# Routing softmax denominators through the DRAM round trip of the attention output, and writing the column means to DRAM straight from SBUF

A Trainium2 kernel in Tile, reviewed for correctness before it was run.

## The reference

~~~python
import numpy as np
import jax
import jax.numpy as jnp
def _softmax(x, axis=-1):
    return jax.nn.softmax(x, axis=axis)
def _gelu(x):
    return jax.nn.gelu(x, approximate=True)
def _silu(x):
    return jax.nn.silu(x)
def _sigmoid(x):
    return jax.nn.sigmoid(x)
def _layernorm(x, axis=-1, eps=1e-5):
    m = jnp.mean(x, axis=axis, keepdims=True)
    v = jnp.var(x, axis=axis, keepdims=True)
    return (x - m) / jnp.sqrt(v + eps)
def _scatter_add(tgt, idx, src, axis=0):
    return tgt.at[idx].add(src)
def _segment_sum(src, seg, n):
    return jax.ops.segment_sum(src, seg, n)
kernel_name = 'mk_adj_resnorm_d2_adj_256_a046ff'
def setup_inputs(seed: int = 0):
    np.random.seed(seed)
    _w = jnp.asarray
    def _rec_inputs():
        import jax
        import jax.numpy as jnp
        _gk = jax.random.key(seed)
        x = -0.0003929 + 0.9999 * jax.random.normal(jax.random.fold_in(_gk, 1), (16, 1024, 256), jnp.float32)
        _w = (1.0 + jnp.arange(1024, dtype=jnp.float32)) ** -0.5
        _w = _w / _w.mean()
        _pij = jnp.clip(0.03125 * _w[:, None] * _w[None, :], 0.0, 1.0)
        _a = jax.random.uniform(jax.random.fold_in(_gk, 2), (1024, 1024)) < _pij
        _a = jnp.logical_or(_a, jnp.swapaxes(_a, -1, -2))
        _a = jnp.logical_or(_a, jnp.eye(1024, dtype=bool))
        _af = _a.astype(jnp.float32)
        _af = _af * jax.random.uniform(jax.random.fold_in(_gk, 3), (1024, 1024), jnp.float32, 0.05, 1)
        adj = _af
        return x, adj
    x, adj = _rec_inputs()
    def _L0_gnn_setup():
        import jax, jax.numpy as jnp
        import numpy as np
        EPS = 1e-05
        def _batchnorm(x, gamma, beta):
            mu = jnp.mean(x, axis=0)
            var = jnp.var(x, axis=0)
            return (x - mu) * jax.lax.rsqrt(var + EPS) * gamma + beta
        key = jax.random.key(seed)
        ks = jax.random.split(key, 4)
        b, n, d, h, o = (32, 2048, 256, 512, 256)
        features = jax.random.normal(ks[0], (b, n, d), dtype=jnp.float32)
        A = jax.random.uniform(ks[1], (n, n), dtype=jnp.float32)
        lim1 = float(np.sqrt(6.0 / (d + h)))
        W1 = jax.random.uniform(ks[2], (h, d), minval=-lim1, maxval=lim1, dtype=jnp.float32)
        b1 = jnp.zeros((h,), jnp.float32)
        lim2 = float(np.sqrt(6.0 / (h + o)))
        W2 = jax.random.uniform(ks[3], (o, h), minval=-lim2, maxval=lim2, dtype=jnp.float32)
        b2 = jnp.zeros((o,), jnp.float32)
        g1 = jnp.ones((h,), jnp.float32)
        be1 = jnp.zeros((h,), jnp.float32)
        g2 = jnp.ones((o,), jnp.float32)
        be2 = jnp.zeros((o,), jnp.float32)
        return {'features': features, 'A': A, 'W1': W1, 'b1': b1, 'g1': g1, 'be1': be1, 'W2': W2, 'b2': b2, 'g2': g2, 'be2': be2}
    _L0_gnn_all = _L0_gnn_setup()
    _L0_gnn_in = {k: v for k, v in _L0_gnn_all.items() if k in ('W1', 'b1', 'g1', 'be1', 'W2', 'b2', 'g2', 'be2', )}
    del _L0_gnn_all
    def _L1_gnn_setup():
        import jax, jax.numpy as jnp
        import numpy as np
        HEADS = 4
        key = jax.random.key(seed)
        k1, k2, k3 = jax.random.split(key, 3)
        B, N, C = (16, 1024, 256)
        x = jax.random.normal(k1, (B, N, C), dtype=jnp.float32)
        para = jnp.ones((1, C, 32, 32), dtype=jnp.float32)
        adj = jax.random.normal(k2, (N, N), dtype=jnp.float32)
        kv_w = jax.random.normal(k3, (C, 2 * C), dtype=jnp.float32) * 0.02
        return {'x': x, 'para': para, 'adj': adj, 'kv_w': kv_w}
    _L1_gnn_all = _L1_gnn_setup()
    _L1_gnn_in = {k: v for k, v in _L1_gnn_all.items() if k in ('para', 'kv_w', )}
    del _L1_gnn_all
    return {
        "x": x,
        "adj": adj,
        "L0_gnn_W1": _L0_gnn_in["W1"],
        "L0_gnn_b1": _L0_gnn_in["b1"],
        "L0_gnn_g1": _L0_gnn_in["g1"],
        "L0_gnn_be1": _L0_gnn_in["be1"],
        "L0_gnn_W2": _L0_gnn_in["W2"],
        "L0_gnn_b2": _L0_gnn_in["b2"],
        "L0_gnn_g2": _L0_gnn_in["g2"],
        "L0_gnn_be2": _L0_gnn_in["be2"],
        "L1_gnn_para": _L1_gnn_in["para"],
        "L1_gnn_kv_w": _L1_gnn_in["kv_w"],
    }
def reference(x, adj, L0_gnn_W1, L0_gnn_b1, L0_gnn_g1, L0_gnn_be1, L0_gnn_W2, L0_gnn_b2, L0_gnn_g2, L0_gnn_be2, L1_gnn_para, L1_gnn_kv_w):
    import jax
    import jax.numpy as jnp
    def _L0_gnn_ref(features, A, W1, b1, g1, be1, W2, b2, g2, be2):
        import jax, jax.numpy as jnp
        import numpy as np
        EPS = 1e-05
        def _batchnorm(x, gamma, beta):
            mu = jnp.mean(x, axis=0)
            var = jnp.var(x, axis=0)
            return (x - mu) * jax.lax.rsqrt(var + EPS) * gamma + beta
        b, n, d = features.shape
        A_norm = A + jnp.eye(n, dtype=A.dtype)
        deg = jnp.sum(A_norm, axis=0) + jnp.sum(A_norm, axis=1) - jnp.diagonal(A_norm)
        dinv = jax.lax.rsqrt(deg)
        A_hat = A_norm * dinv[:, None] * dinv[None, :]
        agg = jnp.einsum('nm,bmd->bnd', A_hat, features)
        x = agg.reshape(-1, d)
        h = jax.nn.relu(_batchnorm(x @ W1.T + b1, g1, be1))
        out = h @ W2.T + b2
        out = _batchnorm(out, g2, be2)
        return out.reshape(b, n, -1)
    def _L1_gnn_ref(x, para, adj, kv_w):
        import jax, jax.numpy as jnp
        import numpy as np
        HEADS = 4
        B, N, C = x.shape
        h = HEADS
        hd = C // h
        fea = jnp.transpose(x, (0, 2, 1))
        c_adj = jnp.mean(fea, axis=1)
        diff = c_adj[:, None, :] - c_adj[:, :, None]
        A = jnp.abs(jnp.abs(jax.nn.sigmoid(diff) - 0.5) - 0.5) * 2.0
        A_s = (A + jnp.transpose(A, (0, 2, 1))) * 0.5
        Wg = adj[None, :, :] * A_s
        g = jnp.einsum('bcn,bnm->bcm', fea, Wg)
        g = jax.nn.relu(g * para.reshape(1, C, N))
        q = jnp.transpose(g, (0, 2, 1)).reshape(B, N, h, hd).transpose(0, 2, 1, 3)
        kv = (x @ kv_w).reshape(B, N, 2, h, hd).transpose(2, 0, 3, 1, 4)
        k, v = (kv[0], kv[1])
        scale = (1.0 + 1e-06) / (np.sqrt(hd) + 1e-06)
        attn = jax.nn.softmax(jnp.einsum('bhnd,bhmd->bhnm', q, k) * scale, axis=-1)
        out = jnp.einsum('bhnm,bhmd->bhnd', attn, v)
        return out.transpose(0, 2, 1, 3).reshape(B, N, C)
    x = _layernorm(x + _L0_gnn_ref(x, adj, L0_gnn_W1, L0_gnn_b1, L0_gnn_g1, L0_gnn_be1, L0_gnn_W2, L0_gnn_b2, L0_gnn_g2, L0_gnn_be2), axis=-1)
    x = _layernorm(x + _L1_gnn_ref(x, L1_gnn_para, adj, L1_gnn_kv_w), axis=-1)
    return x
~~~

## The kernel before

This version passed the check below.

Parts that the change does not touch are left out, as marked.

~~~python
from contextlib import ExitStack
import concourse.bass as bass
import concourse.tile as tile
from concourse import mybir
from concourse.bass import ts
from concourse.masks import make_identity
from concourse._compat import with_exitstack
F32 = mybir.dt.float32
AF = mybir.ActivationFunctionType
OP = mybir.AluOpType
AX = mybir.AxisListType
PSUM = bass.MemoryType.PSUM
DRAM = bass.MemoryType.DRAM
P = 128
EPS = 1e-5
HEADS = 4
@with_exitstack
def gnn_norm_attention_kernel(
    ctx: ExitStack,
    tc: tile.TileContext,
    x: bass.AP,
    adj: bass.AP,
# ... lines 23 to 33 left out
):
    nc = tc.nc
    B, N, C = x.shape
    H = W1.shape[0]
    NT = N // P
    CT = C // P
    HT = H // P
    FB = 512
    NH = N // FB
    HD = C // HEADS
    scale = (1.0 + 1e-6) / (HD**0.5 + 1e-6)
    const = ctx.enter_context(tc.tile_pool(name="const", bufs=1))
    dram = ctx.enter_context(tc.tile_pool(name="dram", bufs=1, space=DRAM))
    ctx.enter_context(tc.manual_schedule())
    ident = const.tile([P, P], F32, name="ident")
    make_identity(nc, ident)
    ones = const.tile([P, 1], F32, name="ones")
    nc.vector.memset(ones, 1.0)
    mhalf = const.tile([P, NT], F32, name="mhalf")
# ... lines 53 to 59 left out
    def load_vec(src, n, name):
        t = const.tile([P, n], F32, name=name)
        with nc.allow_non_contiguous_dma(reason="a few hundred numbers"):
            nc.sync.dma_start(t, src.rearrange("(c p) -> p c", p=P))
        return t
    yT_all = dram.tile([B, NT, C, P], F32, name="yT")
    y_chunk = [[yT_all[b][:, ts(c, P), :].rearrange("i p n -> p i n") for c in range(CT)] for b in range(B)]
    Q = 32
    NQ = P // Q
    y_blk = [yT_all[b].rearrange("i (d e) (q n) -> q e (i d) n", e=Q, q=NQ) for b in range(B)]
    o_dram = {(b, h): dram.tile([NT // NH, C, P], F32, name=f"o{b}_{h}") for b in range(B) for h in range(NH)}
    x1_dram = {
        (b, j): dram.tile([CT, 2 * P, P], F32, name=f"x1_{b}_{j}") for b in range(2, B) for j in range(NT // 2)
    }
    st2_dram = dram.tile([2, C], F32, name="st2_d")
    c_dram = [dram.tile([NT, P], F32, name=f"crow_d{b}") for b in range(B)]
    AR = 4
    LDP = 2
    s2 = const.tile([P, CT], F32, name="s2")
    t2 = const.tile([P, CT], F32, name="t2")
    def seven(product, u, v, out, done=lambda i, j: None):
        nc.scalar.copy(u, product(1))
        yield
        nc.vector.tensor_add(out[0][0], product(2), u)
# ... lines 84 to 100 left out
    with ExitStack() as l0:
        w0 = l0.enter_context(tc.tile_pool(name="w0", bufs=1))
        hp = l0.enter_context(tc.tile_pool(name="hp", bufs=9))
        W1T = w0.tile([P, CT, H], F32, name="W1T")
        W2T = w0.tile([P, HT, C], F32, name="W2T")
        st1 = w0.tile([P, HT, B * NH, 6], F32, name="st1")
        units = [(b, h) for b in range(B) for h in range(NH)]
        KEEP = 4
        h_dram = [dram.tile([P, HT, FB], F32, name=f"h{u}") for u in range(len(units) - KEEP)]
        hT = {}
        st2 = w0.tile([P, CT, B * NH, 6], F32, name="st2")
        aggT = []
        def bn_moments(st, c, name):
            mv = w0.tile([P, 2], F32, name=f"mv_{name}{c}")
            nc.vector.bn_aggr(mv, st[:, c].rearrange("p k s -> p (k s)"))
            rs = w0.tile([P, 1], F32, name=f"rs_{name}{c}")
            rsqrt(rs, mv[:, 1:2], EPS)
            return mv, rs
        def bn_affine(mv, rs, c, g, be, bias, s, t, name):
            col = slice(c, c + 1)
            mu = w0.tile([P, 1], F32, name=f"mu_{name}{c}")
# ... lines 122 to 125 left out
        s1 = w0.tile([P, HT], F32, name="s1")
        t1 = w0.tile([P, HT], F32, name="t1")
        with ExitStack() as ph1:
            ahp = ph1.enter_context(tc.tile_pool(name="ahp", bufs=1))
            xp = ph1.enter_context(tc.tile_pool(name="xp", bufs=2))
            tmp = ph1.enter_context(tc.tile_pool(name="tmp", bufs=1))
            aggp = ph1.enter_context(tc.tile_pool(name="aggp", bufs=2))
            ps = ph1.enter_context(tc.tile_pool(name="ps1", bufs=4, space=PSUM))
            adj_r = adj.rearrange("(c p) m -> p c m", p=P)
            A = []
            for i in range(0, NT, 2):
                t = hp.tile([P, 2, N], F32, tag="h", name=f"A{i}")
                nc.sync.dma_start(t, adj_r[:, i : i + 2, :])
                A += [t[:, 0, :], t[:, 1, :]]
            xts = {}
            def load_x(b):
                if b < B:
                    xts[b] = xp.tile([P, NT, C], F32, tag="x", name=f"x{b}")
                    nc.sync.dma_start(xts[b], x[b].rearrange("(c p) d -> p c d", p=P))
            wn = xp.tile([P, HT * C + CT * H], F32, tag="x", name="wn")
            w1n = wn[:, : HT * C].rearrange("p (c d) -> p c d", c=HT)
            w2n = wn[:, HT * C :].rearrange("p (c d) -> p c d", c=CT)
            nc.sync.dma_start(w1n, W1.rearrange("(c p) d -> p c d", p=P))
            nc.sync.dma_start(w2n, W2.rearrange("(c p) d -> p c d", p=P))
            load_x(0)
            load_x(1)
            b1t, g1t, be1t = (load_vec(v, HT, n) for v, n in ((b1, "b1t"), (g1, "g1t"), (be1, "be1t")))
            b2t, g2t, be2t = (load_vec(v, CT, n) for v, n in ((b2, "b2t"), (g2, "g2t"), (be2, "be2t")))
            AhT = ahp.tile([P, NT, N], F32, name="AhT")
            KB = FB // P
            row = w0.tile([P, NT], F32, name="row")
            col = w0.tile([P, NH, NT], F32, name="col")
            diag = w0.tile([P, NT], F32, name="diag")
            scr = w0.tile([P, P], F32, name="scr")
            junk = aggp.tile([P, CT, N], F32, tag="agg", name="junk")
            for h in range(NH):
                rows = range(h * KB, (h + 1) * KB)
                for i in rows:
                    blk = A[i][:, ts(i, P)]
                    nc.vector.tensor_add(blk, blk, ident)
                    nc.vector.scalar_tensor_tensor(
                        scr, blk, 1.0, ident, op0=OP.mult, op1=OP.mult, accum_out=diag[:, i : i + 1]
                    )
                    if i % 2:
                        nc.vector.tensor_reduce(row[:, i : i + 1], A[i], AX.X, OP.add)
                    else:
                        nc.scalar.activation(junk[:, 0, :], A[i], AF.Copy, accum_out=row[:, i : i + 1])
                for j in range(NT):
                    p = ps.tile([P, FB], F32, tag="ah"[j % 2], name="pat")
                    for k, i in enumerate(rows):
                        nc.tensor.transpose(p[:, ts(k, P)], A[i][:, ts(j, P)], ident)
                    dst, acc = AhT[:, j, ts(h, FB)], col[:, h, j : j + 1]
                    if j % 2:
                        nc.vector.tensor_scalar(dst, p, 1.0, 0.0, op0=OP.mult, op1=OP.add, accum_out=acc)
                    else:
                        nc.scalar.activation(dst, p, AF.Copy, accum_out=acc)
            deg = w0.tile([P, NT], F32, name="deg")
# ... lines 183 to 185 left out
            dinv = w0.tile([P, NT], F32, name="dinv")
            rsqrt(dinv, deg, 0.0)
            def scale_half(h):
                p = ps.tile([P, FB], F32, tag="h", name="pdr")
# ... lines 190 to 195 left out
            for c in range(HT):
                p = ps.tile([P, FB], F32, tag="a", name="pw1")
# ... lines 198 to 200 left out
            for c in range(CT):
                p = ps.tile([P, FB], F32, tag="a", name="pw2")
# ... lines 203 to 207 left out
            KN = NT // 2
            bq = [[AhT[:, i * KN : (i + 1) * KN, ts(h, FB)] for h in range(NH)] for i in range(2)]
            T = ahp.tile([P, 3, KN, FB], F32, name="T")
# ... lines 211 to 219 left out
            def sums_x(b):
                if b < B:
                    (x00, x01), (x10, x11) = blocks_x(b)
                    t = xp.tile([P, 3, KN, P], F32, tag="s", name=f"sx{b}")
# ... lines 224 to 228 left out
            def aggregate(b):
                g = aggp.tile([P, CT, N], F32, tag="agg", name=f"agg{b}")
                aggT.append(g)
                out_q = [[g[:, c, ts(h, FB)] for h in range(NH)] for c in range(CT)]
                if b == 0:
                    for h in range(NH):
                        for c in range(CT):
                            p = ps.tile([P, FB], F32, tag="a", name="pa")
# ... lines 237 to 247 left out
                else:
# ... lines 249 to 252 left out
                    def product(n):
                        p = ps.tile([P, FB], F32, tag="a", name="pa")
# ... lines 255 to 257 left out
                    u, v = (tmp.tile([P, FB], F32, tag=n, name=f"{n}{b}") for n in "uv")
                    yield from seven(product, u, v, out_q)
                load_x(b + 2)
            HH = H // 2
            wq = [[W1T[:, j, ts(i, HH)] for j in range(CT)] for i in range(2)]
            SW = w0.tile([P, 4, HH], F32, name="SW")
# ... lines 264 to 268 left out
            def hidden_blocks(b):
# ... lines 270 to 273 left out
                for u in unit:
                    hT[u] = hp.tile([P, HT, FB], F32, tag="h", name=f"hT{u}")
                nc.gpsimd.tensor_sub(b01, b11, b01)
                def half(f):
                    def product(n):
                        p = ps.tile([P, FB], F32, tag="h", name="ph")
# ... lines 280 to 284 left out
                    u, v = (tmp.tile([P, FB], F32, tag=f"{n}{f}", name=f"{n}{f}_{b}") for n in "uv")
# ... lines 286 to 301 left out
            def hidden(b, h, f):
                p = ps.tile([P, FB], F32, tag="h", name="ph")
# ... lines 304 to 322 left out
            for f in range(HT):
                for h in range(NH):
                    u = (B - 1) * NH + h
                    if f == 0:
                        hT[u] = hp.tile([P, HT, FB], F32, tag="h", name=f"hT{u}")
# ... lines 328 to 331 left out
        right = lambda name, bufs: ctx.enter_context(tc.tile_pool(name=name, bufs=bufs, side="right"))
# ... lines 333 to 335 left out
        RD = keep.tile([P, B * NT + 1, HEADS], F32, name="RD")
        ones32 = keep.tile([P, 32], F32, name="ones32")
        stq = keep.tile([P, 2, C // Q], F32, name="stq")
        nc.gpsimd.memset(ones32, 1.0)
        kvw = keep.tile([P, CT, 2 * C], F32, name="kvw")
        para_sb = keep.tile([P, CT, N], F32, name="para_sb")
# ... lines 342 to 344 left out
        def load_adj():
            n = len(adjs)
            if n < B * NT:
                t = adjp.tile([P, N], F32, tag="adj", name=f"adj{n}")
# ... lines 349 to 357 left out
        def load(b, j):
            shape = [P, CT, 2 * P] if b == 0 else [P, 2, C]
            yts[b, j] = ldp.tile(shape, F32, tag="yt", name=f"yt{b}_{j}")
            xrs[b, j] = ldp.tile([P, 2, C], F32, tag="xr", name=f"xr{b}_{j}")
# ... lines 362 to 375 left out
        with ExitStack() as ph2:
            yp = ph2.enter_context(tc.tile_pool(name="yp", bufs=3))
            tmp = ph2.enter_context(tc.tile_pool(name="tmp2", bufs=2))
            ps = ph2.enter_context(tc.tile_pool(name="ps2", bufs=8, space=PSUM, reuse_waits="tile"))
            KF = HT // 2
            wq = [[W2T[:, j * KF : (j + 1) * KF, ts(i, P)] for j in range(2)] for i in range(CT)]
            SV = tmp.tile([P, 4, KF, P], F32, tag="SV", bufs=1, name="SV")
# ... lines 383 to 387 left out
            KB_ = KEEP // NH
            pairs = [list(range(B - KB_, B))] + [[b, b + 1] for b in range(0, B - KB_, 2)]
            def fetch(u):
                hT[u] = hp.tile([P, HT, FB], F32, tag="h", name=f"hL{u}")
# ... lines 392 to 398 left out
            def second(b, lead, final):
# ... lines 400 to 403 left out
                ys = [yp.tile([P, CT, FB], F32, tag="y", bufs=4, name=f"y{u}") for u in unit]
                def product(n):
                    p = ps.tile([P, FB], F32, tag="a", name="po")
# ... lines 407 to 416 left out
                u, v = (tmp.tile([P, FB], F32, tag=n, name=f"{n}2_{b}") for n in "uv")
# ... lines 418 to 439 left out
            for k, pair in enumerate(pairs):
# ... lines 441 to 444 left out
                if not ahead:
                    for j in range(LDP):
                        load(0, j)
                    for j in range(LDP, NT // 2):
                        t = accp.tile([P, 2, FB], F32, tag="acc", name=f"first{j}")
                        yts[0, j] = t[:, 0, :].rearrange("p (c n) -> p c n", c=CT)
                        xrs[0, j] = t[:, 1, :].rearrange("p (a c) -> p a c", a=2)
                        fetch_rows(0, j)
                gens = [second(b, k == 0, not ahead and b == pair[-1]) for b in pair]
                for n in range(7):
                    for g in gens:
                        next(g)
                    if 2 <= n and ahead:
                        first(ahead.pop(0))
    NP = HEADS // 2
    den_lo, den_hi = 1e-20, 1e30
    def ln_stats(sm, r, name):
        n = r.shape[1]
        mv = sm.tile([P, n, 2], F32, tag="mv", name=f"mv_{name}")
        for a in range(n):
            st = sm.tile([P, 6], F32, tag="st", bufs=2, name=f"st_{name}_{a}")
            nc.vector.bn_stats(st, r[:, a, :])
            nc.vector.bn_aggr(mv[:, a, :], st)
        rs = sm.tile([P, n], F32, tag="rs", name=f"rs_{name}")
# ... lines 469 to 472 left out
    def fast():
      with ExitStack() as fx:
        pool = lambda name, bufs, **k: fx.enter_context(tc.tile_pool(name=name, bufs=bufs, **k))
        x1p = pool("x1p", 12)
        x1Tp = pool("x1Tp", 1)
        crp = pool("crp", 1)
# ... lines 479 to 482 left out
        ep = pool("ep", 6)
        otp = pool("otp", 3)
        sm = pool("sm", 10)
        rp = pool("rp", 4)
        ps_s = pool("ps_s", 2, space=PSUM)
        ps_t = pool("ps_t", 4, space=PSUM)
        x1s, x1Ts, css, crows, mvs, wgs = {}, {}, {}, {}, {}, {}
        kTs, qTs, vs, S, E, ACC, O, OT, DT = {}, {}, {}, {}, {}, {}, {}, {}, {}
        pg, hcs = {}, {}
        def bn2(b, j):
# ... lines 493 to 495 left out
        def constants_q():
            with nc.allow_non_contiguous_dma(reason="a few hundred numbers"):
                for k, t in enumerate((s2, t2)):
                    nc.sync.dma_start(st2_dram[k].rearrange("(k p) -> p k", p=P), t)
                for q in range(NQ):
                    nc.sync.dma_start(
                        stq[q * Q : (q + 1) * Q], st2_dram.rearrange("s (d e) -> e s d", e=Q)
                    )
        def bn2_q(b, j):
            y = yts[b, j].rearrange("p a (d n) -> p a d n", n=Q)
            for k, op in enumerate((OP.mult, OP.add)):
                sc = stq[:, k, :].unsqueeze(1).unsqueeze(3).to_broadcast([P, 2, C // Q, Q])
                nc.gpsimd.tensor_tensor(y, y, sc, op)
        def rows(b, j):
            x1s[b, j] = x1p.tile([P, 2, C], F32, tag="x1", name=f"x1_{b}_{j}")
            nc.vector.transpose(x1s[b, j].rearrange("p a c -> p (a c)"), yts[b, j].rearrange("p a c -> p (a c)"))
            nc.vector.tensor_add(x1s[b, j], x1s[b, j], xrs[b, j])
        def begin(b):
            x1Ts[b] = x1Tp.tile([P, CT, N], F32, tag="x1T", name=f"x1T_{b}")
            css[b] = sm.tile([P, NT], F32, tag="cs", bufs=2, name=f"cs_{b}")
        def ln1_a(b, j):
            if b == 0:
                p = ps_t.tile([P, 2, C], F32, tag="t", name="py")
                for a in range(2):
                    for c in range(CT):
                        nc.tensor.transpose(p[:, a, ts(c, P)], yts[b, j][:, c, ts(a, P)], ident)
                x1s[b, j] = x1p.tile([P, 2, C], F32, tag="x1", name=f"x1_{b}_{j}")
                nc.vector.tensor_add(x1s[b, j], p, xrs[b, j])
            mv, rs = ln_stats(sm, x1s[b, j], f"a{b}_{j}")
            nm = sm.tile([P, 2], F32, tag="nm", name=f"nm_a{b}_{j}")
# ... lines 526 to 530 left out
        def ln1_b(b, j):
            nm, rs = mvs.pop((b, j))
            for a in range(2):
                r = x1s[b, j][:, a, :]
                i = 2 * j + a
                nc.scalar.activation(
                    r, r, AF.Identity, bias=nm[:, a : a + 1], scale=rs[:, a : a + 1], accum_out=css[b][:, i : i + 1]
                )
        XB = {}
        def put_x1(b, j):
            for c in range(CT):
                nc.sync.dma_start(
                    x1_dram[b, j][c].rearrange("(a p) f -> p a f", p=P), x1s[b, j][:, :, ts(c, P)]
                )
        def get_x1(b, j):
            t = XB[b, j] = ldp.tile([P, CT * 2 * P], F32, tag="yt", name=f"xb{b}_{j}")
            blk = x1_dram[b, j].rearrange("c (m n) (q f) -> q n (c m) f", n=Q, q=NQ)
            for q in range(NQ):
                nc.sync.dma_start(
                    t[q * Q : (q + 1) * Q].rearrange("p (m f) -> p m f", f=Q), blk[q]
                )
        def x1_v(b, j):
            nc.vector.transpose(x1Ts[b][:, :, ts(j, 2 * P)], XB.pop((b, j)).rearrange("p (c n) -> p c n", c=CT))
        def x1_t(b, j):
            p = ps_t.tile([P, CT, 2 * P], F32, tag="t", name="px")
            for a in range(2):
                for c in range(CT):
                    nc.tensor.transpose(p[:, c, ts(a, P)], x1s[b, j][:, a, ts(c, P)], ident)
            nc.vector.tensor_copy(x1Ts[b][:, :, ts(j, 2 * P)], p)
        def means(b):
            nc.vector.tensor_scalar_mul(css[b], css[b], 1.0 / C)
            hcs[b] = sm.tile([P, NT], F32, tag="hcs", bufs=2, name=f"hcs_{b}")
            nc.vector.tensor_scalar_mul(hcs[b], css[b], 0.5)
        def crow(b):
            crows[b] = crp.tile([P, N], F32, tag="crow", name=f"crow_{b}")
            if b == 0:
                for h in range(NH):
                    p = ps_t.tile([P, FB], F32, tag="t", name="pc")
                    for k in range(FB // P):
                        j = h * (FB // P) + k
                        nc.tensor.transpose(p[:, ts(k, P)], css[b][:, j : j + 1].to_broadcast([P, P]), ident)
                    nc.scalar.copy(crows[b][:, ts(h, FB)], p)
                return
            p = ps_t.tile([P, FB], F32, tag="t", name="pc")
            nc.tensor.transpose(p[:NT, :P], css[b], ident)
            t = crows[b][:NT, :P]
            nc.scalar.copy(t, p[:NT, :P])
            nc.sync.dma_start(c_dram[b], t)
            nc.sync.dma_start(crows[b], c_dram[b].rearrange("j p -> (j p)").partition_broadcast(P))
        SIGNED = 5
        def wg_a(b, i):
            t = wgp.tile([P, N], F32, tag="wg", name=f"wg_{b}_{i}")
            wgs[b, i] = t
            if i < SIGNED:
                nc.scalar.activation(t, crows[b], AF.Tanh, bias=hcs[b][:, i : i + 1], scale=-0.5)
            else:
                nc.scalar.activation(t, crows[b], AF.Abs, bias=css[b][:, i : i + 1], scale=-1.0)
                nc.scalar.activation(t, t, AF.Tanh, scale=-0.5)
        def wg_b(b, i):
# ... lines 590 to 595 left out
        def gate(b, i):
            wg_a(b, i)
            for k in range(i - 2, i + 1) if i == NT - 1 else (i - 2,):
                if k >= 0:
                    wg_b(b, k)
        def keys(b, c, h):
            if h == 0:
                kTs[b, c] = kp.tile([P, N], F32, tag="kT", name=f"kT_{b}_{c}")
            p = ps_t.tile([P, FB], F32, tag="t", name="pk")
            for k in range(CT):
                nc.tensor.matmul(
                    p, kvw[:, k, ts(c, P)], x1Ts[b][:, k, ts(h, FB)], start=(k == 0), stop=(k == CT - 1)
                )
            (nc.vector.tensor_copy if b == 0 else nc.scalar.copy)(kTs[b, c][:, ts(h, FB)], p)
        def values(b, j):
            if j == 0:
                vs[b] = vp.tile([P, NT, C], F32, tag="v", name=f"v_{b}")
            p = ps_t.tile([P, FB], F32, tag="t", name="pv")
            for a in range(2):
                for k in range(CT):
# ... lines 616 to 621 left out
                    )
            nc.scalar.copy(vs[b][:, j : j + 2, :], p.rearrange("p (a c) -> p a c", a=2))
        def graph(b, m):
            h, c, k = m // (CT * NT), m // NT % CT, m % NT
            if k == 0:
                pg[b] = ps_t.tile([P, FB], F32, tag="t", name="pg")
# ... lines 628 to 632 left out
        def queries(b, c, h, p):
            qs = qTs[b, c, h] = qp.tile([P, FB], F32, tag="qT", name=f"qT_{b}_{c}_{h}")
            nc.vector.tensor_mul(qs, p, para_sb[:, c, ts(h, FB)])
            nc.vector.tensor_scalar(qs, qs, 0.0, scale, op0=OP.max, op1=OP.mult)
        def step(g):
            b, s = divmod(g, NS)
            hf, pair, cp = s // (NP * NT // 2), s // (NT // 2) % NP, s % (NT // 2)
            return b, hf, pair, cp
        def scores(g):
            b, hf, pair, cp = step(g)
            for a in range(2):
                cb = 2 * cp + a
                t = ps_s.tile([P, 2, FB], F32, tag="s", name=f"s{g}_{a}")
                for r in range(2):
                    for h in range(2):
                        nc.tensor.matmul(
                            t[r * HD : (r + 1) * HD, h, :],
                            kTs[b, pair][h * HD : (h + 1) * HD, ts(2 * cb + r, HD)],
                            qTs[b, pair, hf][h * HD : (h + 1) * HD, :],
                            start=True,
                            stop=True,
                        )
                S[g, a] = t
        def exps(g):
            for a in range(2):
                E[g, a] = ep.tile([P, 2, FB], F32, tag="e", name=f"e{g}_{a}")
                nc.scalar.activation(E[g, a], S.pop((g, a)), AF.Exp)
        def sums(g):
            b, hf, pair, cp = step(g)
            if cp == 0:
                ACC[b, hf, pair] = accp.tile([P, 2, FB], F32, tag="acc", name=f"acc{g}")
                nc.vector.tensor_add(ACC[b, hf, pair], E[g, 0], E[g, 1])
            else:
                for a in range(2):
                    nc.vector.tensor_add(ACC[b, hf, pair], ACC[b, hf, pair], E[g, a])
        def by_pe(b, hf):
            return b == B - 1 and hf == NH - 1
        def attend(g):
            b, hf, pair, cp = step(g)
            if cp == 0:
                O[b, hf, pair] = [ps_t.tile([P, FB], F32, tag="t", name=f"o{g}_{r}") for r in range(2)]
            for a in range(2):
                cb = 2 * cp + a
                for r in range(2):
                    for h in range(2):
                        nc.tensor.matmul(
                            O[b, hf, pair][r][h * HD : (h + 1) * HD, :],
                            vs[b][r * HD : (r + 1) * HD, cb, pair * P + h * HD : pair * P + (h + 1) * HD],
                            E[g, a][r * HD : (r + 1) * HD, h, :],
                            start=(cb == 0),
                            stop=(cb == NT - 1),
                        )
                E.pop((g, a))
            if cp == NT // 2 - 1:
                t = otp.tile([P, FB], F32, tag=f"ot{pair}", bufs=1, name=f"ot{g}")
                o = O.pop((b, hf, pair))
                nc.scalar.copy(t, o[0])
                nc.vector.tensor_add(t, o[1], t)
                if by_pe(b, hf):
                    OT[b, hf, pair] = t
                else:
                    nc.sync.dma_start(
                        o_dram[b, hf][:, ts(pair, P), :].rearrange("i p n -> p i n"),
                        t.rearrange("p (i n) -> p i n", n=P),
                    )
        def dens(b, hf):
            p = ps_t.tile([P, FB], F32, tag="t", name="pd")
            for pair in range(NP):
                acc = ACC.pop((b, hf, pair))
                for h in range(2):
                    k = 32 * (2 * pair + h)
                    nc.tensor.matmul(p[k : k + 32, :], ones32, acc[:, h, :], start=True, stop=True)
            DT[b, hf] = otp.tile([P, FB], F32, tag="dt", bufs=1, name=f"dt{b}_{hf}")
            nc.scalar.copy(DT[b, hf], p)
        R = {}
        KB = FB // P
        def recips(b, hf):
            p = ps_t.tile([P, KB, P], F32, tag="t", name="pr")
            for k in range(KB):
                nc.tensor.transpose(p[:, k, :], DT[b, hf][:, ts(k, P)], ident)
            i = b * NT + hf * KB
            nc.vector.reciprocal(
                RD[:, i : i + KB, :], p.rearrange("p k (h r) -> p k h r", r=32)[:, :, :, 0]
            )
        OB = {}
        def back(b, j):
            hf, k = divmod(2 * j, KB)
            p = OB[b, j] = ps_t.tile([P, 2, C], F32, tag="t", name="pf")
            for a in range(2):
                for pair in range(NP):
                    nc.tensor.transpose(p[:, a, ts(pair, P)], OT[b, hf, pair][:, ts(k + a, P)], ident)
        def fetch_o(b, j):
            hf, k = divmod(2 * j, KB)
            t = OB[b, j] = otp.tile([P, 2, C], F32, tag="ob", bufs=2, name=f"ob{b}_{j}")
            blk = o_dram[b, hf].rearrange("i (d e) (q n) -> q e (i d) n", e=Q, q=NQ)
            for q in range(NQ):
                nc.sync.dma_start(
                    t[q * Q : (q + 1) * Q].rearrange("p a (d n) -> p (a d) n", n=Q),
                    blk[q][:, ts(k // 2, 2 * C // Q), :],
                )
        def finish_a(b, j):
            hf, k = divmod(2 * j, KB)
            pool_r = (rp, "r") if b < B - 1 else (x1p, "x1")
            r = pool_r[0].tile([P, 2, C], F32, tag=pool_r[1], name=f"r_{b}_{j}")
            if by_pe(b, hf):
                p = OB.pop((b, j))
            else:
                p = r
                nc.vector.transpose(
                    r.rearrange("p a c -> p (a c)"), OB.pop((b, j)).rearrange("p a c -> p (a c)")
                )
            rd = RD[:, b * NT + 2 * j : b * NT + 2 * j + 2, :].rearrange("p a h -> p (a h)")
            nc.vector.tensor_mul(
                r.rearrange("p a (h d) -> p (a h) d", h=HEADS),
                p.rearrange("p a (h d) -> p (a h) d", h=HEADS),
                rd.unsqueeze(2).to_broadcast([P, 2 * HEADS, HD]),
            )
            nc.vector.tensor_add(r, r, x1s.pop((b, j)))
            mv, rs = ln_stats(sm, r, f"z{b}_{j}")
            nm = sm.tile([P, 2], F32, tag="nm", name=f"nm_{b}_{j}")
# ... lines 753 to 757 left out
        def finish_b(b, j):
            r, rs, nm = R.pop((b, j))
            for a in range(2):
                nc.scalar.activation(
                    r[:, a, :], r[:, a, :], AF.Identity, bias=nm[:, a : a + 1], scale=rs[:, a : a + 1]
                )
            nc.sync.dma_start(out[b, ts(j, 2 * P), :].rearrange("(a p) c -> p a c", p=P), r)
        last = (B - 1) * NT
        def range_so_far():
            flat = RD[:, :last, :].rearrange("p a h -> p (a h)")
            for k, op in enumerate((OP.max, OP.max, OP.min, OP.min)):
                if k % 2 == 0:
                    nc.vector.tensor_reduce(RD[:, B * NT, k : k + 1], flat, AX.X, op)
                else:
                    nc.vector.tensor_copy(RD[:, B * NT, k : k + 1], RD[:, B * NT, k - 1 : k])
        badi = []
        def range_all():
            flat = RD[:, last:, :].rearrange("p a h -> p (a h)")
            mm = sm.tile([P, 4], F32, tag="mm", bufs=1, name="mm")
            nc.vector.tensor_reduce(mm[:, 0:1], flat, AX.X, OP.max)
# ... lines 778 to 780 left out
            pf = ps_t.tile([P, FB], F32, tag="t", name="pflag")
            nc.tensor.matmul(pf[:1, :2], ones, mm[:, 2:4], start=True, stop=True)
            bad = sm.tile([1, 2], F32, tag="bad", bufs=1, name="bad")
            nc.vector.tensor_scalar(bad, pf[:1, :2], -1.0, float(P), op0=OP.mult, op1=OP.add)
            badi.append(keep.tile([1, 1], mybir.dt.int32, name="badi"))
            nc.vector.tensor_add(badi[0], bad[:, 0:1], bad[:, 1:2])
        NS = NT // 2 * NP * NH
        NC = NS // 2
        NK = NT // 2
        at, between = {}, {}
        def put(w, t, f, *a):
            at.setdefault(w * NC + t, []).append((f, a))
        WG = (3, 3, 2)
        KV = (2, 3, 3)
        QG = (4, 6, 5, 5, 6, 6)
        for b in range(B):
            for hf in range(NH):
                t = (hf + 1) * (NC // NH)
                put(b, t, dens, b, hf)
                put(b, t, recips, b, hf)
                for k in range(KB // 2):
                    j = hf * (KB // 2) + k
                    if b * NH + hf < B * NH - 3:
                        t_f, t_a, t_b = (t + 1, t + 2 + k, t + 6 + k) if hf == 0 else (t + 1, t + 4 + k, t + 6 + k)
                    elif not by_pe(b, hf):
                        t_f, t_a, t_b = t, t + 2 * k, t + 2 + 2 * k if b < B - 1 else (t + 2, NC + 1)[k]
                    else:
                        t_f, t_a, t_b = t, t + 1 + k, t + 2 + k
                    put(b, t_f, back if by_pe(b, hf) else fetch_o, b, j)
                    if t_a == t:
                        between[(b * NC + t) * 2 + NK // 2] = [(finish_a, (b, j))]
                    else:
                        put(b, t_a, finish_a, b, j)
                    put(b, t_b, finish_b, b, j)
            if b == 0:
                continue
            if b > 1:
                put(b - 2, 2, begin, b)
                for j in range(NT // 2):
                    put(b - 2, j, load, b, j)
                    put(b - 2, j + 1, bn2_q, b, j)
                    put(b - 2, j + 2, rows, b, j)
                    put(b - 2, j + 2, ln1_a, b, j)
                    put(b - 2, j + 3, ln1_b, b, j)
                    put(b - 2, j + 3, put_x1, b, j)
                    put(b - 2, 5 + j // 2 * 2, get_x1, b, j)
                    put(b - 2, min(6 + j, NC), x1_v, b, j)
                put(b - 2, NC - 2, means, b)
                put(b - 2, NC - 1, crow, b)
            i = 0
            for t, n in enumerate(WG):
                for i in range(i, i + n):
                    put(b - 1, t, gate, b, i)
                i += 1
            kv = [(keys, (b, c, h)) for h in range(NH) for c in range(CT)]
            kv += [(values, (b, j)) for j in range(0, NT, 2)]
            for t, n in enumerate(KV):
                for _ in range(n):
                    f, a = kv.pop(0)
                    put(b - 1, t, f, *a)
            m = 0
            for t, n in enumerate(QG):
                for m in range(m, m + n):
                    put(b - 1, NC - len(QG) + t, graph, b, m)
                m += 1
        put(B - 1, 4, range_so_far)
        put(B - 1, NC + 2, range_all)
        nsteps = B * NS
        order = (dens, recips, x1_t, finish_a, fetch_o, finish_b, x1_v, rows, ln1_a, ln1_b, put_x1, get_x1, means, load, crow)
        rank = {f: k for k, f in enumerate(order)}
        short = (dens, recips, x1_t, back)
        def is_short(fa):
            f, a = fa
# ... lines 854 to 862 left out
        def arrange(pieces):
# ... lines 864 to 866 left out
            first += [fa for fa in pieces if fa[0] is bn2_q]
            alone = [fa for fa in pieces if fa[0] in (dens, back, recips, crow)]
            few = [fa for fa in pieces if fa not in first + gates + many + alone]
            few.sort(key=lambda fa: rank.get(fa[0], len(rank)))
            few_pe = [fa for fa in few if is_short(fa)]
            order = spread(many, few_pe) if len(many) < len(few_pe) else spread(few_pe, many)
            if few_pe and many and order[0][0] in long:
                order.remove(few_pe[0])
                order.insert(0, few_pe[0])
            for fa in few:
                if not is_short(fa):
                    at_ = 0
                    for k, o in enumerate(order):
# ... lines 880 to 882 left out
            if any(fa[0] is graph for fa in many):
                order = gates + order
            else:
                order = spread(order, gates)
            for fs, k in (((dens, back), 1), ((recips,), 2)):
                k = ([n for n, fa in enumerate(order) if fa[0] in long] + [len(order)] * 3)[k]
                order[k:k] = [fa for fa in alone if fa[0] in fs]
# ... lines 890 to 894 left out
        def graph0(k):
            if k == 0:
                PG0.extend(ps_s.tile([P, 2, FB], F32, tag="s", name=f"pg0_{h}") for h in range(NH))
# ... lines 898 to 996 left out
    def general(b):
      with ExitStack() as gx:
        one = gx.enter_context(tc.tile_pool(name="one", bufs=1))
        two = gx.enter_context(tc.tile_pool(name="two", bufs=2))
        sm = gx.enter_context(tc.tile_pool(name="smg", bufs=2))
        ps_s = gx.enter_context(tc.tile_pool(name="gs", bufs=1, space=PSUM))
        ps_t = gx.enter_context(tc.tile_pool(name="gt", bufs=2, space=PSUM))
        ps_o = gx.enter_context(tc.tile_pool(name="go", bufs=1, space=PSUM))
        yt = one.tile([P, CT, N], F32, name="g_yt")
# ... lines 1006 to 1010 left out
        x1 = one.tile([P, NT, C], F32, name="g_x1")
        nc.sync.dma_start(x1, x[bass.ds(b, 1)].rearrange("o (c p) d -> p (o c) d", p=P))
        x1T = one.tile([P, CT, N], F32, name="g_x1T")
        cs = one.tile([P, NT], F32, name="g_cs")
# ... lines 1015 to 1018 left out
        for j in range(NT):
            r = x1[:, j, :]
            p = ps_t.tile([P, FB], F32, tag="t", name="g_py")
# ... lines 1022 to 1026 left out
            p = ps_t.tile([P, FB], F32, tag="t", name="g_px")
# ... lines 1028 to 1031 left out
        crow = one.tile([P, N], F32, name="g_crow")
        for j in range(NT):
            p = ps_t.tile([P, FB], F32, tag="t", name="g_pc")
            nc.tensor.transpose(p[:, :P], cs[:, j : j + 1].to_broadcast([P, P]), ident)
            nc.scalar.copy(crow[:, ts(j, P)], p[:, :P])
        wg = one.tile([P, NT, N], F32, name="g_wg")
        for i in range(NT):
# ... lines 1039 to 1041 left out
            at_ = two.tile([P, N], F32, tag="adj", name=f"g_adj{i}")
            nc.sync.dma_start(at_, adj[ts(i, P), :])
            nc.vector.scalar_tensor_tensor(t, t, 1.0, at_, op0=OP.add, op1=OP.mult)
        kT = one.tile([P, CT, N], F32, name="g_kT")
        qT = one.tile([P, CT, N], F32, name="g_qT")
        v = one.tile([P, NT, C], F32, name="g_v")
        for c in range(CT):
            for h in range(NH):
                p = ps_t.tile([P, FB], F32, tag="t", name="g_pk")
# ... lines 1051 to 1055 left out
                p = ps_t.tile([P, FB], F32, tag="t", name="g_pg")
# ... lines 1057 to 1063 left out
        for j in range(NT):
            p = ps_t.tile([P, FB], F32, tag="t", name="g_pv")
# ... lines 1066 to 1068 left out
        for i in range(NT):
            o = ps_o.tile([P, C], F32, tag="o", name="g_o")
            den = sm.tile([P, HEADS], F32, tag="den", name="g_den")
            for h in range(HEADS):
                p0 = (h % 2) * HD
                s = ps_s.tile([P, N], F32, tag="s", name="g_s")
# ... lines 1075 to 1082 left out
                nm = sm.tile([P, 1], F32, tag="nm", name="g_nm")
                nc.vector.reduce_max(nm, s, AX.X, negate=True)
                e = two.tile([P, N], F32, tag="e", name="g_e")
                nc.scalar.activation(e, s, AF.Exp, bias=nm, scale=1.0, accum_out=den[:, h : h + 1])
                et = two.tile([P, N], F32, tag="et", name="g_et")
                for m in range(NH):
                    p = ps_t.tile([P, FB], F32, tag="t", name="g_pe")
# ... lines 1090 to 1097 left out
            r = two.tile([P, C], F32, tag="r", name="g_r")
# ... lines 1099 to 1107 left out
_INS = [
# ... lines 1109 to 1121 left out
_OUTS = [((16, 1024, 256), "float32")]
def kernel(**inputs):
# ... lines 1124 to 1130 left out
    for name in _INS:
        a = _np.ascontiguousarray(inputs[name])
        arrays[f"in_{name}_dram"] = a
        args.append(
            nc.dram_tensor(f"in_{name}_dram", a.shape, _mybir.dt.from_np(a.dtype), kind="ExternalInput").ap()
        )
    for i, (shape, dtype) in enumerate(_OUTS):
        dt = _mybir.dt.from_np(_np.dtype(dtype))
        args.append(nc.dram_tensor(f"out_{i}_dram", shape, dt, kind="ExternalOutput").ap())
# ... lines 1140 to 1145 left out
~~~

## The change

The change takes work off TensorE and PSUM in the attention loop. Each half batch's softmax denominators are stored as 32 extra rows of `o_dram`, so the block fetch and the VectorE 32x32 transpose that already turn the attention output also bring the denominators into row layout. `finish_a` then takes their reciprocals directly, and the PE transposes in `recips` remain only for the last half batch. `crow` likewise drops its PE transpose and PSUM copy and stores `css[b]` to `c_dram` with a transposing access pattern.

~~~diff
--- before.py
+++ after.py
@@ -66,9 +66,11 @@
     y_chunk = [[yT_all[b][:, ts(c, P), :].rearrange("i p n -> p i n") for c in range(CT)] for b in range(B)]
     Q = 32
     NQ = P // Q
     y_blk = [yT_all[b].rearrange("i (d e) (q n) -> q e (i d) n", e=Q, q=NQ) for b in range(B)]
-    o_dram = {(b, h): dram.tile([NT // NH, C, P], F32, name=f"o{b}_{h}") for b in range(B) for h in range(NH)}
+    DR = 8
+    CD = C + HEADS * DR
+    o_dram = {(b, h): dram.tile([NT // NH, CD, P], F32, name=f"o{b}_{h}") for b in range(B) for h in range(NH)}
     x1_dram = {
         (b, j): dram.tile([CT, 2 * P, P], F32, name=f"x1_{b}_{j}") for b in range(2, B) for j in range(NT // 2)
     }
     st2_dram = dram.tile([2, C], F32, name="st2_d")
@@ -570,13 +572,10 @@
                         j = h * (FB // P) + k
                         nc.tensor.transpose(p[:, ts(k, P)], css[b][:, j : j + 1].to_broadcast([P, P]), ident)
                     nc.scalar.copy(crows[b][:, ts(h, FB)], p)
                 return
-            p = ps_t.tile([P, FB], F32, tag="t", name="pc")
-            nc.tensor.transpose(p[:NT, :P], css[b], ident)
-            t = crows[b][:NT, :P]
-            nc.scalar.copy(t, p[:NT, :P])
-            nc.sync.dma_start(c_dram[b], t)
+            with nc.allow_non_contiguous_dma(reason="a thousand numbers"):
+                nc.sync.dma_start(c_dram[b].rearrange("j p -> p j"), css[b])
             nc.sync.dma_start(crows[b], c_dram[b].rearrange("j p -> (j p)").partition_broadcast(P))
         SIGNED = 5
         def wg_a(b, i):
             t = wgp.tile([P, N], F32, tag="wg", name=f"wg_{b}_{i}")
@@ -690,12 +689,13 @@
                 nc.vector.tensor_add(t, o[1], t)
                 if by_pe(b, hf):
                     OT[b, hf, pair] = t
                 else:
-                    nc.sync.dma_start(
-                        o_dram[b, hf][:, ts(pair, P), :].rearrange("i p n -> p i n"),
-                        t.rearrange("p (i n) -> p i n", n=P),
-                    )
+                    put_o(b, hf, slice(pair * P, (pair + 1) * P), t)
+        def put_o(b, hf, rows_, t):
+            nc.sync.dma_start(
+                o_dram[b, hf][:, rows_, :].rearrange("i p n -> p i n"), t.rearrange("p (i n) -> p i n", n=P)
+            )
         def dens(b, hf):
             p = ps_t.tile([P, FB], F32, tag="t", name="pd")
             for pair in range(NP):
                 acc = ACC.pop((b, hf, pair))
@@ -703,8 +703,11 @@
                     k = 32 * (2 * pair + h)
                     nc.tensor.matmul(p[k : k + 32, :], ones32, acc[:, h, :], start=True, stop=True)
             DT[b, hf] = otp.tile([P, FB], F32, tag="dt", bufs=1, name=f"dt{b}_{hf}")
             nc.scalar.copy(DT[b, hf], p)
+            if not by_pe(b, hf):
+                for k in range(HEADS):
+                    put_o(b, hf, slice(C + k * DR, C + (k + 1) * DR), DT[b, hf][32 * k : 32 * k + DR, :])
         R = {}
         KB = FB // P
         def recips(b, hf):
             p = ps_t.tile([P, KB, P], F32, tag="t", name="pr")
@@ -722,31 +725,33 @@
                 for pair in range(NP):
                     nc.tensor.transpose(p[:, a, ts(pair, P)], OT[b, hf, pair][:, ts(k + a, P)], ident)
         def fetch_o(b, j):
             hf, k = divmod(2 * j, KB)
-            t = OB[b, j] = otp.tile([P, 2, C], F32, tag="ob", bufs=2, name=f"ob{b}_{j}")
+            t = OB[b, j] = otp.tile([P, 2, CD], F32, tag="ob", bufs=2, name=f"ob{b}_{j}")
             blk = o_dram[b, hf].rearrange("i (d e) (q n) -> q e (i d) n", e=Q, q=NQ)
             for q in range(NQ):
                 nc.sync.dma_start(
                     t[q * Q : (q + 1) * Q].rearrange("p a (d n) -> p (a d) n", n=Q),
-                    blk[q][:, ts(k // 2, 2 * C // Q), :],
+                    blk[q][:, ts(k // 2, 2 * CD // Q), :],
                 )
         def finish_a(b, j):
             hf, k = divmod(2 * j, KB)
-            pool_r = (rp, "r") if b < B - 1 else (x1p, "x1")
-            r = pool_r[0].tile([P, 2, C], F32, tag=pool_r[1], name=f"r_{b}_{j}")
+            pool_r = (rp, "r") if b < B - 1 or not by_pe(b, hf) else (x1p, "x1")
+            rd = RD[:, b * NT + 2 * j : b * NT + 2 * j + 2, :]
             if by_pe(b, hf):
+                r = pool_r[0].tile([P, 2, C], F32, tag=pool_r[1], name=f"r_{b}_{j}")
                 p = OB.pop((b, j))
             else:
-                p = r
+                t = pool_r[0].tile([P, 2, CD], F32, tag=pool_r[1], name=f"r_{b}_{j}")
                 nc.vector.transpose(
-                    r.rearrange("p a c -> p (a c)"), OB.pop((b, j)).rearrange("p a c -> p (a c)")
+                    t.rearrange("p a c -> p (a c)"), OB.pop((b, j)).rearrange("p a c -> p (a c)")
                 )
-            rd = RD[:, b * NT + 2 * j : b * NT + 2 * j + 2, :].rearrange("p a h -> p (a h)")
+                nc.vector.reciprocal(rd, t[:, :, C:].rearrange("p a (h r) -> p a h r", r=DR)[:, :, :, 0])
+                p = r = t[:, :, :C]
             nc.vector.tensor_mul(
-                r.rearrange("p a (h d) -> p (a h) d", h=HEADS),
-                p.rearrange("p a (h d) -> p (a h) d", h=HEADS),
-                rd.unsqueeze(2).to_broadcast([P, 2 * HEADS, HD]),
+                r.rearrange("p a (h d) -> p a h d", h=HEADS),
+                p.rearrange("p a (h d) -> p a h d", h=HEADS),
+                rd.unsqueeze(3).to_broadcast([P, 2, HEADS, HD]),
             )
             nc.vector.tensor_add(r, r, x1s.pop((b, j)))
             mv, rs = ln_stats(sm, r, f"z{b}_{j}")
             nm = sm.tile([P, 2], F32, tag="nm", name=f"nm_{b}_{j}")
@@ -796,9 +801,10 @@
         for b in range(B):
             for hf in range(NH):
                 t = (hf + 1) * (NC // NH)
                 put(b, t, dens, b, hf)
-                put(b, t, recips, b, hf)
+                if by_pe(b, hf):
+                    put(b, t, recips, b, hf)
                 for k in range(KB // 2):
                     j = hf * (KB // 2) + k
                     if b * NH + hf < B * NH - 3:
                         t_f, t_a, t_b = (t + 1, t + 2 + k, t + 6 + k) if hf == 0 else (t + 1, t + 4 + k, t + 6 + k)
~~~

## The check

The check is the build for the chip, then a run in the instruction-level simulator with its race detector on. The run must end, and the outputs must be finite and agree with the reference within bounds. The ways it can end:

A. it passes
B. a data race: two accesses to the same memory (SBUF, PSUM or DRAM) that nothing orders, a PSUM bank conflict among them
C. a semaphore race: a wait that different increments can meet, or an increment or clear that is not ordered with a wait and can change what the wait sees
D. deadlock or hang: instructions wait on each other for ever, whether the build finds the cycle, the simulator stops, or the run times out
E. NaN or inf turns up in an output or on the way
F. wrong values: finite, but they differ from the reference by more than the check allows
G. a read of memory that was never written or still holds another tile's data, or an access out of bounds
H. the build refuses the kernel: no space, an operand or instruction that the hardware rules do not allow, or a check of the builder such as low-precision accumulation
I. the chip stops the program with an error

## The review, before the run

**1. Order of `dens` and `fetch_o` (least trusted).** Before the change, `fetch_o` needed only the two stores made at the end of `attend`. Now it reads all `CD` = 288 rows of `o_dram[b, hf]`. Rows 256 to 287 are written only by `put_o(...)` inside `dens`. Tile tracks dependencies in program order, so a fetch emitted before `dens` does not wait for it.

With NS=16 and NC=8, `dens` sits at t=4 or t=8.
- For `b * NH + hf < 29` the fetch is at t+1, which is safe.
- For (14,1) and (15,0) the second branch gives `t_f = t`. `dens` and both fetches then share one slot, absolute 120 and 124.

In `arrange`, `dens` belongs to `alone`, while `fetch_o` is most likely in `few`. `few` enters `order` first, and `alone` is inserted afterwards at `([n ... in long] + [len(order)] * 3)[k]`.
- The last `keys`, `values` and `graph` pieces are put at `b - 1` = 14, t ≤ 7, so at absolute 119 or earlier.
- Slots 120 and 124 therefore hold no long piece, and k becomes `len(order)`.
- Slot 120 comes out as `fetch_o, fetch_o, dens`. Slot 124 also ends with `dens`.

The older code fits this reading. `finish_a` with `t_a == t` was moved to `between`, and it depended on `recips`, another `alone` piece.

In this order the DMA for `ob14_2` reads rows of `o14_1` that nothing has written. The simulator fills them with NaN, and `nc.vector.reciprocal(rd, t[:, :, C:]...)` would consume them. The later `put_o` would only be ordered as a write after that read. The lines left out after `order[k:k]`, and the main loop, could still reorder the pieces.

**2. SBUF space.** `r` grows from 2048 to 2304 bytes in 4 slots, and `ob` grows equally in 2, for 1536 bytes more per partition. `x1p` keeps its size because `[P, 2, CD]` goes to `rp`. The total is not visible, so some risk remains.

**3. Slots of `rp`.** (15,0) and (15,1) now use `r`.
- Batch 14 lives over 6–10, 7–11, 8–10 and 10–12, a peak of 4.
- Batch 15 adds 12–14 and 14–17 on the same clock. Four slots suffice.

`ob` order is as before, with `finish_a` ranked before `fetch_o`. `dt` has one slot; its new DMA readers are emitted right after the copy, so no cycle forms.

**4. Layout.** 288 = 9·32.
- `blk[q]` is [32, 36, 32] and the slice `ts(k // 2, 18)` covers two row tiles. The target view is [32, 18, 32], so shapes match.
- `i` and `d` merge, since 9·32·128 equals the stride of `i`.
- The VectorE transpose gives `t[n, a, c] = o[i, c, n]`, on 576 columns (18 blocks).
- Column 256 + 8h holds head h, because `dens` stores partitions `32 * k` to `32 * k + DR` there. The `[:, :, :, 0]` pick is right.

**5. Normalisation.** `rd.unsqueeze(3)` broadcasts over [P, 2, 4, 64], three free dims, as `bn2_q` already uses. `r = t[:, :, :C]` has row step 288. `ln_stats`, the activations and the output DMA index it per `a`. In-place use after the reciprocal is ordered by tile dependencies.

**6. `RD` and the range check.** `range_so_far` at 124 reads batches 0 to 14. The last such `finish_a`, (14,3), is at 122, and (14,2) is at step 242. `range_all` at 130 follows `recips` at 128 and the last `finish_a` for (15,0) and (15,1) at 126. Both are safe.

**7. `crow`.** `c_dram[b]` gets `css[p, j]` at [j, p], the same values as before. The non-contiguous store is allowed explicitly, and the `stq` path already does the same. The broadcast read follows on the same DRAM tile, and one PSUM tile fewer is used.

**8. PSUM and numerics.** The `dens` matmuls are unchanged. A denominator moved as float32 and then inverted gives the same value as before. No new PSUM bank sharing appears.

Chances: A 0.30, B 0.03, C 0.01, D 0.04, E 0.19, F 0.03, G 0.32, H 0.07, I 0.01.

Forecast: G

## The result

The version produced NaN or inf.

~~~text
NonfiniteError: o14_1_101 has 2048 nan elements, 11.11111111111111%
~~~

## The repair

A later version passed the same check. Against the failing version:

~~~diff
--- before.py
+++ after.py
@@ -887,18 +887,22 @@
                             at_ = k + 1
                     order.insert(at_, fa)
             if any(fa[0] is graph for fa in many):
                 order = gates + order
             else:
                 order = spread(order, gates)
             for fs, k in (((dens, back), 1), ((recips,), 2)):
                 k = ([n for n, fa in enumerate(order) if fa[0] in long] + [len(order)] * 3)[k]
                 order[k:k] = [fa for fa in alone if fa[0] in fs]
+            if any(fa[0] is dens for fa in alone):
+                k = [fa[0] for fa in order].index(dens)
+                late = [fa for fa in order[:k] if fa[0] is fetch_o]
+                order = [fa for fa in order[:k] if fa not in late] + [order[k]] + late + order[k + 1 :]
             return first + order + [fa for fa in alone if fa[0] is crow]
         def gate0(i):
             wg_a(0, i)
             wg_b(0, i)
         PG0 = []
         def graph0(k):
             if k == 0:
                 PG0.extend(ps_s.tile([P, 2, FB], F32, tag="s", name=f"pg0_{h}") for h in range(NH))
             for h in range(NH):
~~~

## Why

**The fault.** `fetch_o` was given a new input, but its place in the schedule was kept. Before the change `o_dram[b, hf]` held 256 rows, all stored at the end of `attend`. Now it holds `CD = C + HEADS * DR` = 288. Rows 256 to 287 are stored only inside `dens`, by `put_o(b, hf, slice(C + k * DR, C + (k + 1) * DR), ...)`, while `fetch_o` reads all 288.

Tile takes dependencies from the order in which the code issues accesses. A fetch issued before `dens` has no earlier write of those rows to wait for. The later store becomes a write that waits for the read.

**Where that happens.** NS = 16 and NC = 8. For `b * NH + hf < B * NH - 3`, that is below 29, the fetch is put at `t + 1` and follows `dens`. The pair (14,1) has index 29 and takes the second branch, `t_f, t_a, t_b = t, ...`. So `dens(14,1)`, `fetch_o(14,2)` and `fetch_o(14,3)` all fall into slot 14·8 + 8 = 120.

Within a slot `arrange` decides. `dens` is in `alone` and is inserted late, by `order[k:k] = [...]`. With no long piece in the slot, k is `len(order)`, so both fetches come first. The pair (15,0), slot 124, takes the same branch.

**The message.** Each of the four DMAs in a `fetch_o` reads [32, 18, 32] elements, which is 18432. The 18 blocks are two row tiles of 9, and the ninth block of each is the denominators. That gives 2·32·32 = 2048 elements, and 2048 / 18432 is 1/9, or 11.11 %.

The count therefore fits one fetch DMA reading `o14_1` with every attention row written and no denominator row written. The tile named is the DRAM source, so the NaN was found at the fetch, before the transpose or the reciprocal.

**The repair.** The four lines after `order[k:k]` find `dens`, collect the `fetch_o` pieces in front of it (`late`), and put them directly behind it. The stores now precede the reads in issue order, so Tile makes the fetch wait for them. This cures the cause: the values are written before they are read, and no check is relaxed.

A slot holds at most one `dens` (t is 4 or 8). By the `put` calls, only slots 120 and 124 hold both `dens` and a `fetch_o`, so other slots keep their order. The rest of the printed diff is context. The wider `ob` and `r` tiles, the layout of the added rows, the new reciprocal and the `crow` store were left alone, and the repaired version passed.

**Not settled.** The definition of `long` and the loop that issues the slots are not printed. If `long` held `fetch_o`, k would be 1 and one fetch would still come before `dens`. The message does not say which of the eight fetch DMAs of `o14_1` it stopped on. Slot 124 was not reached as a failure of its own. Setting `t_f` to `t + 1` for these two pairs might also need `finish_a` moved later; not run.

## On a chip

Yes, by the code: the fetch would read whatever bytes lie in the unwritten rows of `o_dram`, and their reciprocals would scale the second half of batch 14 and the first half of batch 15, giving wrong output without an error unless those bytes happened to be right or the range check on `RD` happened to object. What HBM holds there is shown by nothing above; that the two DMAs need a wait between them rests on the Trainium skill page "DMA: Bandwidth & Descriptors", which says a shared queue orders no later read behind an earlier write.

## The review in hindsight

The review named the cause and chose another letter. Item 1 found the two slots, the order `fetch_o, fetch_o, dens`, and the tile: "the DMA for `ob14_2` reads rows of `o14_1` that nothing has written". The deciding step was to compare what `fetch_o` reads after the change with who writes it, and then to check every branch of `t_f` instead of only the common `t + 1`.

The next sentence held the right letter: "The simulator fills them with NaN". The forecast was nonetheless G at 0.32 against E at 0.19. Here the rows are allocated, in bounds and belong to the live DRAM tile `o14_1`, read as float32; the fetch met the NaN filling in them, and a non-finite check on the operand reported that.

One detail differs. The review expected the reciprocal to consume the NaN, while the run stopped on the DRAM operand of the fetch itself. The one risk left open in items 2 to 8, SBUF space, came to nothing, since the repaired version passed with all of that code unchanged.

## What to carry to other kernels

When an existing read is widened to cover data from a second producer, check the issue order against that new producer in every scheduling branch, the last trips included. Tile orders a read only behind writes issued before it, so a producer issued later in the same slot leaves the read unguarded and raises no race. To place such a failure, divide the reported count by the percentage: the total can be matched with the size of one access, and the fraction shows how much of it was non-finite, to be compared with the part that the late producer writes.
